# A change to a kernel

A Trainium2 kernel in raw Bass. Each change is traced through the code before it is run; then its result is given, and at the end why.

## The inputs

From the reference program:

~~~python
kernel_name = 'mk_macaron_d1_jaxref_r4_6a38c8'
~~~

The reference program's inputs, by name, type and shape:

~~~text
L0_attn_resid: float32 [2, 1024, 1024]
L0_attn_Wq: float32 [1024, 1024]
L0_attn_Wk: float32 [1024, 256]
L0_attn_Wv: float32 [1024, 256]
L0_attn_Wo: float32 [1024, 1024]
L0_ffn_gate_w: float32 [8, 1024]
L0_ffn_base_w: float32 [1024, 1024]
L0_ffn_base_b: float32 [1024]
L0_ffn_lora_A: float32 [8, 16, 1024]
L0_ffn_lora_B: float32 [8, 1024, 16]
~~~

## The kernel

This version passes the check below. Parts that the changes do not touch are left out, as marked.

~~~python
from contextlib import ExitStack
import numpy as np
import concourse.bass as bass
from concourse import mybir
F32 = mybir.dt.float32
F32R = mybir.dt.float32r
BF16 = mybir.dt.bfloat16
U32 = mybir.dt.uint32
ALU = mybir.AluOpType
ACT = mybir.ActivationFunctionType
P = 128
B, T, D = 2, 1024, 1024
N = B * T
KC = D // P
NT = N // P
HALF = 512
NH, NKV, DH = 32, 8, 32
G = NH // NKV
NG = B * NKV
E, R = 8, 16
ER = E * R
WIDE = D + ER + E
# ... lines 23 to 28 stand in the diff
    return pe.matmul(out, stat_lo, mov_hi, start=False, stop=stop)
def wait_apart(eng, sem, value, passed):
    eng.wait_ge(sem, value)
    eng.sem_inc(passed, 1)
def ffn_weights(nc, ctx, name):
    def pair(n, shape):
        return [ctx.enter_context(nc.sbuf_tensor(f"{name}_{n}_{part}", shape, F32R)) for part in ("hi", "lo")]
    return {"wt": pair("wt", [P, KC, WIDE]),
            "bt": pair("bt", [P, D])}
def flat(tile):
    return tile[:, :, :].rearrange("p c n -> p (c n)") if len(tile.shape) == 3 else tile[:, :]
def ffn_stage(nc, name, x_src, x_dst, base_b, consts, ident, chunk_loaded, prep=None, attn=None):
    RAW = 3
    WARM = 16
    PIECE = KC * D // NT
    with ExitStack() as ctx:
        def sb(n, shape, dt):
            return ctx.enter_context(nc.sbuf_tensor(f"{name}_{n}", shape, dt))
        def sem(n):
            return ctx.enter_context(nc.semaphore(f"{name}_{n}"))
        fw = ffn_weights(nc, ctx, name)
        (wt_hi, wt_lo), (bt_hi, bt_lo) = fw["wt"], fw["bt"]
        if prep:
            early = prep["early"]
            raw = flat(early)
# ... lines 54 to 65 left out
        hT_hi = sb("hT_hi", [P, 2, KC, P], F32R)
        hT_lo = sb("hT_lo", [P, 2, KC, P], F32R)
# ... lines 68 to 88 left out
        ps = attn["ps"] if attn else ctx.enter_context(nc.psum_tensor(f"{name}_ps", [P, 8, HALF], F32))
        hT_ps = ps[:, 0:2, :].rearrange("p a (c n) -> p (a c) n", n=P)
        PARTS = [slice(0, 400), slice(400, 800), slice(800, D)]
        def part_ps(part, par):
            return ps[:, 2 + part + (par if part == 2 else 0), 0:PARTS[part].stop - PARTS[part].start]
        def gl_ps(par, a, z):
            at = D - PARTS[2].start
# ... lines 96 to 127 left out
        passed = sem("passed")
# ... lines 129 to 163 left out
        def load_ctx(eng, t, par):
            for part, src in enumerate((attn["ctx_hi"], attn["ctx_lo"])):
                eng.dma_start(ctxT[par][:, part, :, :].bitcast(F32), src[bass.ds(t, 1), :, :, :].rearrange("t c p n -> p (t c) n")).then_inc(ctx_loaded[par], 16)
# ... lines 167 to 180 left out
        def _(sp):
            if prep:
                sp.dma_start(ident[:], consts["identity"]).then_inc(ident_loaded, 16)
            load_x(sp, 0, 0)
            if attn:
                load_ctx(sp, 2, 0)
                load_x(sp, 1, 1)
                sp.dma_start(expert[:], consts["expert"]).then_inc(const_loaded, 16)
            if prep:
                for c in range(KC + 1):
# ... lines 191 to 200 left out
                    if c == 3:
                        sp.dma_start(expert[:], consts["expert"]).then_inc(const_loaded, 16)
# ... lines 203 to 235 left out
            for s in range(4):
                sp.wait_ge(stored[s], 16 * (NT // 4) + (16 if s == 3 else 0))
            if prep:
                sp.wait_ge(copy_stored, 16 * (1 + NT))
        @block.gpsimd
        def _(pool):
            pool.memset(eps[:], EPS).then_inc(eps_set, 1)
            pool.sem_inc(stored[3], 16)
# ... lines 244 to 246 left out
            with pool.Fori(0, NT // 4, 1) as i:
                for u in range(4):
                    pool.wait_ge(h_ready, 4 * i + u + 1)
                    pool.tensor_tensor(x_ring[:, u, :], x_ring[:, u, :], half_bias[:], ALU.add).then_inc(bias_added, 1)
# ... lines 251 to 255 left out
        def _(pe):
            pe.sem_inc(ffn_added, 3)
            pe.sem_inc(low_turned, 1)
            pe.sem_inc(lowT_lo_done, 1)
            pe.sem_inc(ffn_done, 1)
            if attn:
                pe.sem_inc(wo_added, 2)
                pe.sem_inc(wo_done, 2)
                for loaded in ctx_loaded:
                    pe.sem_inc(loaded, 32)
            if prep:
                pe.sem_inc(wq_lo_done, 2)
# ... lines 268 to 271 left out
            def turn_h(t):
# ... lines 273 to 277 left out
                for c in range(KC):
                    last = pe.transpose(hT_ps[:, c, :], h[:, c * P:(c + 1) * P], ident[:])
                last.then_inc(h_turned, 1)
            def base(t, par, part, landing=False):
# ... lines 282 to 289 left out
                for c in range(KC):
                    if landing:
                        pe.wait_ge(w_lo_done, c + 1)
                    last = split_products(pe, out, hT_hi[:, par, c, :], hT_lo[:, par, c, :],
                                          wt_hi[:, c, cols], wt_lo[:, c, cols], c == 0, part == 2 and c == KC - 1)
                if part == 2:
                    last.then_inc(gl_done, 1)
            def pair_chunk(t, c, parts):
                pe.wait_ge(hT_lo_done, t + 1)
                pe.wait_ge(w_lo_done, c + 1)
                for part in parts:
                    cols = slice(PARTS[part].start, WIDE if part == 2 else PARTS[part].stop)
                    last = split_products(pe, pair_ps[t][part], hT_hi[:, t, c, :], hT_lo[:, t, c, :],
                                          wt_hi[:, c, cols], wt_lo[:, c, cols], c == 0, part == 2 and c == KC - 1)
                    if part == 2 and c == KC - 1:
                        last.then_inc(gl_done, 1)
# ... lines 306 to 316 left out
            def project(t, u, banks, added):
                par = u % 2
                pe.wait_ge(ctx_loaded[par], 32 * (t // 2) + 32)
                for half in range(2):
# ... lines 321 to 323 left out
                    for c in range(KC):
                        last = split_products(pe, banks[:, half, :], ctxT[par][:, 0, c, :], ctxT[par][:, 1, c, :],
                                              wo_hi[:, c, cols], wo_lo[:, c, cols], c == 0, c == KC - 1)
                    last.then_inc(wo_done, 1)
# ... lines 328 to 381 left out
        def _(act):
            def high_weight(c):
                act.wait_ge(chunk_loaded[c], 16)
                if c < KC:
                    act.activation(wt_hi[:, c, :], raw_view(c), ACT.Copy, scale=0.5).then_inc(w_hi_done, 1)
                else:
                    act.activation(bt_hi[:], raw_view(c)[:, 0:D], ACT.Copy, scale=2.0).then_inc(w_hi_done, 1)
            def gap_exp(t):
                act.wait_ge(route, ROUTE * t + 3)
                act.activation(expgap[:], gap[:], ACT.Exp, scale=2.0).then_inc(exp_done, 1)
# ... lines 392 to 397 left out
            def high_hT(t, par):
                act.wait_ge(h_turned, t + 1)
                act.activation(hT_hi[:, par, :, :], hT_ps, ACT.Copy).then_inc(hT_hi_done, 1)
# ... lines 401 to 404 left out
            def high_landed(c):
                act.wait_ge(chunk_loaded[c], 32)
                if c < KC:
                    act.activation(wt_hi[:, c, :], wt_lo[:, c, :].bitcast(F32), ACT.Copy, scale=0.5).then_inc(w_hi_done, 1)
                else:
                    act.activation(bt_hi[:], bt_lo[:].bitcast(F32), ACT.Copy, scale=2.0).then_inc(w_hi_done, 1)
# ... lines 411 to 457 left out
        def _(dve):
# ... lines 459 to 466 left out
            def moments(i, t, u):
# ... lines 468 to 472 left out
                for half in range(2):
                    dve.bn_stats(stats[:, half, :], x[:, half * HALF:(half + 1) * HALF]).then_inc(ln_step, 1)
                wait_apart(dve, ln_step, 4 * t + 2, passed)
# ... lines 476 to 486 left out
            def routing(t, par):
                logits = gl_ps(par, ER, ER + E)
                wait_apart(dve, gl_done, t + 1, passed)
                dve.max(top[:], logits).then_inc(route, 1)
                wait_apart(dve, route, ROUTE * t + 1, passed)
# ... lines 492 to 496 left out
                dve.tensor_scalar(onep[:], expgap[:], 1.0, None, ALU.add).then_inc(route, 1)
# ... lines 498 to 505 left out
                dve.tensor_tensor(w_full[:, :, 0], wf1[:], wf2[:], ALU.add).then_inc(route, 1)
# ... lines 507 to 511 left out
            def add_projection(i, t, u, banks=wo_ps):
                x_wait(dve, i, u)
                for half in range(2):
                    cols = slice(half * HALF, (half + 1) * HALF)
                    dve.wait_ge(wo_done, 2 * t + half + 1)
                    dve.tensor_tensor(x_ring[:, u % 4, cols], banks[:, half, :], x_ring[:, u % 4, cols],
                                      ALU.add).then_inc(wo_added, 1)
            def early_norm(j):
                tile = early[:, j, :]
                dve.wait_ge(early_loaded, 16 * (j + 1))
                for half in range(2):
                    dve.bn_stats(early_stats[:, half, :], tile[:, half * HALF:(half + 1) * HALF]).then_inc(early_step, 1)
                wait_apart(dve, early_step, 4 * j + 2, passed)
# ... lines 525 to 532 left out
            def low_landed(c):
                dve.wait_ge(w_hi_done, c + 1)
                lo, hi, scale = (wt_lo[:, c, :], wt_hi[:, c, :], 0.5) if c < KC else (bt_lo[:], bt_hi[:], 2.0)
                dve.scalar_tensor_tensor(lo, lo.bitcast(F32), scale, hi.bitcast(F32), ALU.mult, ALU.subtract).then_inc(w_lo_done, 1)
# ... lines 537 to 542 left out
            def add_ffn(t, u):
                dve.wait_ge(bias_added, t + 1)
                dve.wait_ge(gl_done, t + 1)
                dve.tensor_tensor(x_ring[:, u, PARTS[2]], part_ps(2, u % 2), x_ring[:, u, PARTS[2]],
                                  ALU.add).then_inc(last_added, 1)
                for part, cols in enumerate(PARTS):
# ... lines 549 to 551 left out
                    dve.tensor_tensor(x_ring[:, u, cols], added_ps(part, t, u % 2), x_ring[:, u, cols],
                                      ALU.add).then_inc(ffn_added, 1)
# ... lines 554 to 603 left out
def qkv_stage(nc, x_src, wq, early, w, consts, ident, scr):
    NCH = T // HALF
    TC = HALF // P
    KV = NKV * DH
    WRAW = 4
    NO = KC + KV // P
    with ExitStack() as ctx:
        def sb(n, shape, dt):
            return ctx.enter_context(nc.sbuf_tensor(f"qkv_{n}", shape, dt))
        def sem(n):
            return ctx.enter_context(nc.semaphore(f"qkv_{n}"))
# ... lines 615 to 617 left out
        wkv_raw = sb("wkv_raw", [P, WRAW, 2 * KV], F32)
        hT_hi = sb("hT_hi", [P, NCH, KC, HALF], F32R)
        hT_lo = sb("hT_lo", [P, NCH, KC, HALF], F32R)
# ... lines 621 to 627 left out
        cos = sb("cos", [P, T], F32)
        sin = sb("sin", [P, T], F32)
        rot = early[:, 3, :].rearrange("p (a n) -> p a n", n=HALF)
        rope = sb("rope", [P, 2, HALF], F32)
        rope_hi = sb("rope_hi", [P, 2, HALF], F32R)
        rope_lo = sb("rope_lo", [P, 2, HALF], F32R)
        v_out = sb("v_out", [P, 2, KV], F32)
        ps = ctx.enter_context(nc.psum_tensor("qkv_ps", [P, 8, HALF], F32))
        turned_ps = [ps[:, 2 * i:2 * i + 2, :].rearrange("p a (c n) -> p (a c) n", n=P) for i in range(2)]
        wkv_loaded = [sem(f"wkv_loaded{s}") for s in range(WRAW)]
        x_loaded = [sem(f"x_loaded{s}") for s in range(2)]
        passed = sem("passed")
# ... lines 640 to 643 left out
        wkv_lo_done = sem("wkv_lo_done")
        ln_step = sem("ln_step")
        std_ready = sem("std_ready")
        h_ready = sem("h_ready")
        h_turned = sem("h_turned")
        hT_hi_done = sem("hT_hi_done")
        hT_lo_done = sem("hT_lo_done")
# ... lines 651 to 656 stand in the diff
        lo_done = sem("lo_done")
        out_stored = [sem(f"out_stored{s}") for s in range(2)]
# ... lines 659 to 664 stand in the diff
            with eng.Fori(0, B - 1, 1) as b:
                for ch in range(NCH):
                    step(b, ch, True)
            for ch in range(NCH):
                step(B - 1, ch, ch + 1 < NCH)
        @block.sync
        def _(sp):
            def load_x(t, slot):
                sp.wait_ge(h_ready, t + 1)
                sp.dma_start(x_ring[:, slot, :], x_src[bass.ds(t * P, P), :]).then_inc(x_loaded[slot], 16)
            sp.dma_start(cos[:], consts["rope_cos"]).then_inc(const_loaded, 16)
            sp.dma_start(sin[:], consts["rope_sin"]).then_inc(const_loaded, 16)
            for j in range(KC):
                if j >= WRAW:
                    sp.wait_ge(wkv_lo_done, j - WRAW + 1)
# ... lines 680 to 688 stand in the diff
            pe.sem_inc(ln_step, 4 * TC)
            pe.sem_inc(std_ready, TC)
# ... lines 691 to 696 stand in the diff
            for first_free in (hT_lo_done, h_turned, v_done, ln_step):
                pe.sem_inc(first_free, 1)
            for first_free in out_stored + v_stored:
                pe.sem_inc(first_free, 16)
            def turn_h(b, t, first_tiles=False):
                tile = b * (NCH * TC) + t
                pe.wait_ge(h_ready, tile + 3)
                if not first_tiles:
                    pe.wait_ge(hT_lo_done, tile + 1)
                elif t:
                    pe.wait_ge(hT_lo_done, t)
                hT_ps = turned_ps[t % 2 if first_tiles else 0]
                rows = early[:, t, :] if first_tiles else h
# ... lines 710 to 715 stand in the diff
                pe.wait_ge(hT_lo_done, b * (NCH * TC) + ((ch + 1) * TC + 1))
                for o in range(NO):
                    g = ch * NO + o
                    if o == KC:
                        pe.wait_ge(wkv_lo_done, KC)
# ... lines 721 to 730 stand in the diff
                    t = ch * TC + s
                    pe.wait_ge(v_copied, b * (NCH * TC) + (t + 1))
                    for c in range(KC):
                        tok = slice(s * P, (s + 1) * P)
                        last = split_products(pe, ps[:, 6 + t % 2, 0:KV], hT_hi[:, ch, c, tok], hT_lo[:, ch, c, tok],
                                              wkv_hi[:, c, KV:2 * KV], wkv_lo[:, c, KV:2 * KV], c == 0, c == KC - 1)
                    last.then_inc(v_done, 1)
            run_chunks(pe, step)
        @block.scalar
        def _(act):
            def deviation(b, t):
                act.wait_ge(ln_step, b * (4 * NCH * TC) + (4 * t + 4))
                act.activation(std[:], mv[:, 1:2], ACT.Sqrt, bias=eps[:, 0:1]).then_inc(std_ready, 1)
            def high_hT(b, t, early=False):
                tile = b * (NCH * TC) + t
                act.wait_ge(h_turned, tile + 2)
                act.activation(hT_hi[:, (t // TC) % NCH, :, (t % TC) * P:(t % TC + 1) * P],
                               turned_ps[t % 2 if early else 0], ACT.Copy).then_inc(hT_hi_done, 1)
            def high_out(b, g):
                act.wait_ge(rope_done, b * (NCH * NO) + (g + 3))
                act.wait_ge(out_stored[g % 2], b * (NCH * NO * 16) + (g // 2) * 32 + 16)
                act.activation(rope_hi[:, g % 2, :], rope[:, g % 2, :], ACT.Copy).then_inc(hi_done, 1)
            def store_out(b, g):
                ch, o = g // NO, g % NO
                cols = slice(ch * HALF, (ch + 1) * HALF)
                act.wait_ge(hi_done, b * (NCH * NO) + (g + 1))
                act.wait_ge(lo_done, b * (NCH * NO) + (g + 3))
                for part, buf in enumerate((rope_hi, rope_lo)):
                    q_group = scr[("q_hi", "q_lo")[part]][bass.ds(b * NKV + o % KC, 1), ch, :, :]
                    rows = q_group.rearrange("n r t -> (n r) t") if o < KC \
                        else k_rows[part][bass.ds(b * KV + (o - KC) * P, P), cols]
                    act.dma_start(rows, buf[:, g % 2, :].bitcast(F32)).then_inc(out_stored[g % 2], 16)
            def store_v(b, t):
                act.wait_ge(v_copied, b * (NCH * TC) + (t + 3))
                dst = scr["v"][bass.ds(b * NKV, NKV), t * P:(t + 1) * P, :].rearrange("n t d -> t n d")
                act.dma_start(dst, v_out[:, t % 2, :].rearrange("p (n d) -> p n d", d=DH)).then_inc(v_stored[t % 2], 16)
# ... lines 767 to 769 left out
            for j in range(KC):
                act.wait_ge(wkv_loaded[j % WRAW], 32 * (j // WRAW + 1))
                act.activation(wkv_hi[:, j, :], wkv_raw[:, j % WRAW, :], ACT.Copy).then_inc(wkv_hi_done, 1)
            def step(b, ch, more):
                act.wait_ge(v_done, b * (NCH * TC) + (ch * TC + 1))
                for o in range(NO):
                    g = ch * NO + o
                    if more and o % 2 == 0 and o // 2 < TC:
                        deviation(b, (ch + 1) * TC + o // 2)
# ... lines 779 to 782 left out
                    if more and o % 2 == 1 and o // 2 < TC:
                        high_hT(b, (ch + 1) * TC + o // 2)
                for s in range(TC):
                    t = ch * TC + s
                    act.wait_ge(v_done, b * (NCH * TC) + (t + 2))
                    act.wait_ge(v_stored[t % 2], b * (NCH * TC * 8) + (t // 2) * 16 + 16)
                    act.activation(v_out[:, t % 2, :], ps[:, 6 + t % 2, 0:KV], ACT.Copy).then_inc(v_copied, 1)
                    if s == 0:
                        high_out(b, ch * NO + NO - 1)
                    elif s < 3:
                        store_out(b, ch * NO + NO - 3 + s)
                    store_v(b, t)
            run_chunks(act, step)
            for s in range(2):
                act.wait_ge(out_stored[s], B * NCH * NO * 16 + 16)
                act.wait_ge(v_stored[s], B * NCH * TC * 8 + 16)
        @block.gpsimd
        def _(pool):
            pool.memset(eps[:], EPS).then_inc(eps_set, 1)
            for j in range(KC):
# ... lines 803 to 808 stand in the diff
                pool.tensor_tensor(rope_lo[:, g % 2, :], rope[:, g % 2, :], rope_hi[:, g % 2, :].bitcast(F32),
                                   ALU.subtract).then_inc(lo_done, 1)
            with pool.Fori(0, B, 1) as b:
                for g in range(NCH * NO):
                    cols = slice((g // NO) * HALF, (g // NO + 1) * HALF)
                    pool.wait_ge(swapped, b * (NCH * NO) + (g + 1))
                    pool.tensor_tensor(rot[:, g % 2, :], rot[:, g % 2, :], sin[:, cols], ALU.mult).then_inc(sin_done, 1)
                    if g % NO >= 1:
                        low_part(b, g - 1)
                    if g % NO == NO - 1:
                        low_part(b, g)
        @block.vector
        def _(dve):
            def moments(b, t):
                dve.wait_ge(x_loaded[t % 2], b * (NCH * TC * 8) + 16 * (t // 2 + 1))
                dve.wait_ge(ln_step, 4 * (b * (NCH * TC) + t) + 1)
                for half in range(2):
                    dve.bn_stats(stats[:, half, :], x_ring[:, t % 2, half * HALF:(half + 1) * HALF]).then_inc(ln_step, 1)
                dve.wait_ge(h_ready, b * (NCH * TC) + (t + 2))
                wait_apart(dve, ln_step, 4 * (b * (NCH * TC) + t) + 3, passed)
                dve.bn_aggr(mv[:], stats[:, :, :].rearrange("p a b -> p (a b)")).then_inc(ln_step, 1)
            def normalize(b, t):
                tile = b * (NCH * TC) + t
# ... lines 832 to 836 left out
            def low_hT(b, t, early=False):
                hT_ps = turned_ps[t % 2 if early else 0]
                at = (slice(None), (t // TC) % NCH, slice(None), slice((t % TC) * P, (t % TC + 1) * P))
                dve.wait_ge(hT_hi_done, b * (NCH * TC) + (t + 1))
                dve.tensor_tensor(hT_lo[at], hT_ps, hT_hi[at].bitcast(F32), ALU.subtract).then_inc(hT_lo_done, 1)
            def rope_sum(b, g):
# ... lines 843 to 848 stand in the diff
            dve.wait_ge(const_loaded, CONSTS)
            def step(b, ch, more):
                cols = slice(ch * HALF, (ch + 1) * HALF)
                for o in range(NO):
                    g = ch * NO + o
                    bank = ps[:, 2 + g % 4, :]
# ... lines 855 to 860 stand in the diff
                    dve.wait_ge(lo_done, b * (NCH * NO) + (g + 1))
                    dve.tensor_tensor(rope[:, g % 2, :], bank, cos[:, cols], ALU.mult).then_inc(cos_done, 1)
                    if o >= 1:
                        rope_sum(b, g - 1)
                    if more and o % 2 == 1 and o // 2 < TC:
                        low_hT(b, (ch + 1) * TC + o // 2)
# ... lines 867 to 881 stand in the diff
    PIECE = KC * D // NG
    ROW_LOADS = 2 * 16
    SCALE = float(DH) ** -0.5
    with ExitStack() as ctx:
        def sb(n, shape, dt):
            return ctx.enter_context(nc.sbuf_tensor(f"at_{n}", shape, dt))
        def sem(n):
            return ctx.enter_context(nc.semaphore(f"at_{n}"))
        qs = sb("qs", [KROWS + 2, RING, 2, G, HALF], F32R)
        ks = sb("ks", [KROWS + 2, RING, T], F32R)
        vs = sb("vs", [P, RING, NQ, DH], F32)
        ones = sb("ones", [P, DH], F32)
        probs = sb("probs", [P, PROBS, G, HALF], F32)
        row_max = sb("row_max", [P, 2, G, QH], F32)
        part_max = sb("part_max", [P, G, QH], F32)
        neg_hi = sb("neg_hi", [G * QH, 2, P], F32R)
        neg_lo = sb("neg_lo", [G * QH, 2, P], F32R)
        added = sb("added", [P, G, HALF], F32)
        score_mask = sb("score_mask", [P, MASK], F32)
        sums = sb("sums", [P, HALF], F32)
        sumT = sb("sumT", [P, HALF // DH, DH], F32)
        recipT = sb("recipT", [P, HALF // DH, 1], F32)
        recip = sb("recip", [P, HALF], F32)
        ctxn = sb("ctxn", [P, 2, HALF], F32)
        ctx_hi = sb("ctx_hi", [P, 2, HALF], F32R)
        ctx_lo = sb("ctx_lo", [P, 2, HALF], F32R)
        wo_raw = sb("wo_raw", [P, PIECE], F32)
        slot_ps = [ps[:, b, :] for b in range(SLOTS)]
        score_ps = [ps[:, SLOTS + b, :] for b in range(BANKS)]
        ctx_ps = ps[:, 6, :]
        sum_ps = ps[:, 7, :]
        stacks_loaded = [sem(f"stacks_loaded{r}") for r in range(RING)]
# ... lines 914 to 919 stand in the diff
        wo_lo_done = sem("wo_lo_done")
        ctx_loaded = sem("ctx_loaded")
        projected = sem("projected")
        slot_filled = sem("slot_filled")
        slot_read = sem("slot_read")
# ... lines 925 to 940 left out
        units = [(half, j) for half in range(2) for j in range(QH * (half + 1))]
        NU = len(units)
        LAST = {QH - 1: 0, NU - 1: 1}
        def queries(u):
# ... lines 945 to 956 stand in the diff
        done, at = 0.0, 0
        for it, wgt in zip(first, weight):
            while at < NU - 1 and sum(room[:at + 1]) / sum(room) < (done + wgt / 2) / sum(weight):
                at += 1
            places[at].append(it)
            done += wgt
# ... lines 963 to 969 stand in the diff
                return [(0, TURN_B)] if u == 0 else []
            start = sum(len(pl) for pl in places[:u])
            return [(start + x, it) for x, it in enumerate(places[u])]
        def portions(u, items):
            n = len(items)
            return [items[n * g // G:n * (g + 1) // G] for g in range(G)]
        def position(item, more):
            return next(p for u in range(NU) for p, it in place_items(u, more) if it == item)
# ... lines 978 to 981 left out
        q_src = [scr[k].rearrange("n h (g d) t -> n d (h g) t", d=DH) for k in ("q_hi", "q_lo")]
        def wo_piece(part, n):
            return flat(wo[part])[:, bass.ds(n * PIECE, PIECE)]
        def first_step_over(n):
            return not isinstance(n, int) or n > 0
# ... lines 987 to 996 left out
        def _(sp):
            sp.dma_start(score_mask[:, MASK - P:MASK], consts["score_mask"]).then_inc(const_loaded, 16)
# ... lines 999 to 1003 left out
            def load_k(n, nm, loaded):
                for row, part in enumerate(("k_hi", "k_lo", "k_hi")):
                    sp.dma_start(ks[row * DH:(row + 1) * DH, nm, :].bitcast(F32),
                                 scr[part][bass.ds(n, 1), :, :].rearrange("n d t -> (n d) t")).then_inc(loaded, 16)
            def load_v(n, nm):
                sp.dma_start(vs[:, nm, :, :],
                             scr["v"][bass.ds(n, 1), :, :].rearrange("n (j p) d -> p (n j) d", p=P)).then_inc(stacks_loaded[nm], 16)
            def load(n, nm):
                load_q(n, nm, slice(0, 2 * G), stacks_loaded[nm])
                load_k(n, nm, stacks_loaded[nm])
                load_v(n, nm)
            def load_rows(nm, half, q):
                sp.wait_ge(slot_read, q + (SLOTS + 1))
                for row, src in enumerate((neg_hi, neg_lo)):
                    dst = qs[KROWS + row:KROWS + row + 1, nm, half, :, :].rearrange("p g t -> p (g t)")
                    sp.dma_start(dst.bitcast(F32), src[:, half, :].bitcast(F32)).then_inc(rows_loaded[half], 16)
            def load_ctx(t):
                for part, name in enumerate(("ctx_hi", "ctx_lo")):
                    sp.dma_start(first_ctx[:, part, :, :].bitcast(F32), scr[name][t].rearrange("c p n -> p c n")).then_inc(ctx_loaded, 16)
            def store(n, half):
                sp.wait_ge(clo_done, 2 * n + (half + 3))
                b, kv = n // NKV, n % NKV
# ... lines 1026 to 1037 stand in the diff
                    sp.wait_ge(unit_done, NU * n + PROBS)
                    load(n + 2, (nm + 2) % RING)
                sp.wait_ge(wo_lo_done, n + 1)
                sp.dma_start(wo_raw[:], wo_src[:, bass.ds(n * PIECE, PIECE)]).then_inc(wo_loaded, 16)
                if not more:
                    for half in range(2):
                        sp.wait_ge(ctx_stored[half], 32 * NKV + 16)
                    load_ctx(0)
                if more:
                    load_rows((nm + 1) % RING, 0, SEQ * n + (PRE + position(("turn", 0), more)))
# ... lines 1048 to 1058 left out
        def _(pool):
            pool.memset(ones[:], 1.0).then_inc(const_ready, 1)
            pool.memset(score_mask[:, 0:MASK - P], 0.0).then_inc(const_ready, 1)
            pool.sem_inc(clo_done, 2)
            pool.sem_inc(wo_lo_done, 1)
            def mask(n, u):
                tile = probs[:, u % PROBS, :, 0:P]
                wait_apart(pool, exp_done, NU * G * n + (G * (u + 1) + BANKS), passed)
                pool.affine_select(out=tile, in_=tile, compare_op=ALU.is_ge, fill=0.0, base=0,
                                   pattern=[[0, G], [1, P]], channel_multiplier=-1).then_inc(mask_done, 1)
# ... lines 1069 to 1076 left out
            def add(n, u):
                pool.wait_ge(exp_done, NU * G * n + (G * (u + 1) + BANKS))
                if u == ADDED[1]:
                    pool.wait_ge(unit_done, NU * n + (PROBS + SUMMED + 1 - NU))
                    first = probs[:, ADDED[0] % PROBS, :, :]
                else:
                    pool.wait_ge(added_done, (len(ADDED) - 1) * n + (u - ADDED[1]))
                    first = added[:]
                pool.tensor_tensor(added[:], first, probs[:, u % PROBS, :, :], ALU.add).then_inc(added_done, 1)
# ... lines 1086 to 1113 left out
        def _(pe):
            for count, start in ((slot_read, SLOTS), (exp_done, BANKS), (unit_done, PROBS), (sum_copied, 1), (sum_turned, 1), (recipT_done, 1),
                                 (ctx_copied, 1), (recip_done, 1), (mult_done, 1), (rows_loaded[0], 16),
                                 (rows_loaded[1], 16), (ctx_stored[0], 16), (ctx_stored[1], 16)):
                pe.sem_inc(count, start)
            pe.sem_inc(stacks_loaded[0], 3 * 16)
            pe.wait_ge(const_ready, 3)
            pe.wait_ge(const_loaded, 16)
            def slot_item(it, nm, q, slot, all_read=False):
                pe.wait_ge(slot_read, q + (SLOTS if all_read else 1))
                out = slot_ps[slot]
                if it[0] == "turn":
                    pe.transpose(out[0:G * QH, 0:P], row_max[:, it[1], :, :].rearrange("p g q -> p (g q)"),
                                 ident[:]).then_inc(slot_filled, 1)
                    return
                _, i, g, c = it
                keys = row_keys(i, c)
                pe.matmul(out[:, 0:keys], qs[0:KROWS, nm, i // QH, g, (i % QH) * P:(i % QH + 1) * P],
                          ks[0:KROWS, nm, c * HALF:c * HALF + keys], start=True, stop=True).then_inc(slot_filled, 1)
            def scores(n, nm, u, g):
# ... lines 1134 to 1137 left out
                pe.wait_ge(exp_done, NU * G * n + (u * G + g + 1))
                pe.matmul(score_ps[(u * G + g) % BANKS][:, 0:z - a], ks[:, nm, j * P:(j + 1) * P], qs[:, nm, half, g, a - half * HALF:z - half * HALF],
                          start=True, stop=True).then_inc(scores_done, 1)
            def products(n, nm, u):
                half, j = units[u]
                a, z = queries(u)
                at = slice(a - half * HALF, z - half * HALF)
                if u in diagonal:
                    pe.wait_ge(mask_done, len(diagonal) * n + (diagonal.index(u) + 1))
                else:
                    pe.wait_ge(exp_done, NU * G * n + (G * (u + 1) + BANKS))
                if j == 0:
                    pe.wait_ge(ctx_copied, 2 * n + (half + 1))
                for g in range(G):
                    last = pe.matmul(ctx_ps[g * DH:(g + 1) * DH, at], vs[:, nm, j, :], probs[:, u % PROBS, g, 0:z - a],
# ... lines 1153 to 1156 left out
                if u not in ADDED:
                    for g in range(G):
                        last = pe.matmul(sum_ps[g * DH:(g + 1) * DH, at], ones[:], probs[:, u % PROBS, g, 0:z - a],
                                         start=first_sum, stop=u in LAST)
                if u == SUMMED:
                    pe.wait_ge(added_done, (len(ADDED) - 1) * (n + 1))
# ... lines 1163 to 1176 stand in the diff
                    a = ahead(n, nm, u, more)
                    def slot_items(g):
                        for p, it in portion[g]:
                            if it == first[0]:
                                pe.wait_ge(stacks_loaded[(nm + 1) % RING], turns * LOADS + LOADS)
                            slot_item(it, (nm + 1) % RING, SEQ * n + (PRE + p), (PRE + SEQ * nm + p) % SLOTS, not more)
                    for g in range(G):
# ... lines 1184 to 1190 left out
            pe.wait_ge(exp_done, NU * G * NG + BANKS)
            pe.wait_ge(slot_read, SEQ * (NG - 1) + (PRE + LAST_ITEMS + SLOTS))
            for half in range(2):
                cols = slice(half * HALF, (half + 1) * HALF)
                for c in range(KC):
                    last = split_products(pe, ps[:, 2 + half, :], first_ctx[:, 0, c, :], first_ctx[:, 1, c, :],
                                          wo[0][:, c, cols], wo[1][:, c, cols], c == 0, c == KC - 1)
            last.then_inc(projected, 1)
        @block.scalar
        def _(act):
            def negative(n, half, q, slot):
                act.wait_ge(slot_filled, q + 1)
                act.wait_ge(rows_loaded[half], ROW_LOADS * n + 16)
                act.activation(neg_hi[:, half, :], slot_ps[slot][0:G * QH, 0:P], ACT.Copy, scale=-1.0).then_inc(neg_hi_done, 1)
            def exps(n, u, g):
# ... lines 1206 to 1210 left out
                act.wait_ge(scores_done, NU * G * n + (u * G + g + 1))
                act.activation(probs[:, u % PROBS, g, 0:z - a], score_ps[(u * G + g) % BANKS][:, 0:z - a], ACT.Exp,
                               scale=SCALE).then_inc(exp_done, 1)
            def copy_chunk(n, half):
                act.wait_ge(unit_done, NU * n + (PROBS + (QH, NU)[half]))
# ... lines 1216 to 1218 left out
                act.activation(sums[:], sum_ps, ACT.Copy).then_inc(sum_copied, 1)
            def high(n, half):
                act.wait_ge(mult_done, 2 * n + (half + 2))
                act.wait_ge(ctx_stored[half], 32 * n + 16)
                act.activation(ctx_hi[:, half, :], ctxn[:, half, :], ACT.Copy).then_inc(chi_done, 1)
# ... lines 1224 to 1230 stand in the diff
            def step(n, nm, _, more):
                for u in range(NU):
                    portion = portions(u, place_items(u, more))
                    a = ahead(n, nm, u, more)
                    for g in range(G):
                        if a:
                            exps(a[0], a[2], g)
                        for p, it in portion[g]:
                            if it[0] == "turn":
                                negative(n if it[1] else n + 1, it[1], SEQ * n + (PRE + p), (PRE + SEQ * nm + p) % SLOTS)
# ... lines 1241 to 1251 left out
        def _(dve):
            dve.memset(ks[KROWS:KROWS + 2, :, :].bitcast(F32), 1.0).then_inc(const_ready, 1)
            dve.wait_ge(const_loaded, 16)
            dve.wait_ge(const_ready, 3)
            def slot_item(it, n, q, slot):
                if it[0] == "turn":
                    dve.wait_ge(neg_hi_done, 2 * n + (it[1] + 1))
# ... lines 1259 to 1277 stand in the diff
                wait_apart(dve, sum_copied, chunk + 1, passed)
                dve.transpose(sumT[:].rearrange("p c n -> p (c n)"), sums[:]).then_inc(sum_turned, 1)
                dve.wait_ge(recip_done, chunk)
                dve.wait_ge(sum_turned, chunk + 1)
                dve.reciprocal(recipT[:], sumT[:, :, 0:1]).then_inc(recipT_done, 1)
# ... lines 1283 to 1290 stand in the diff
                        slot_item(it, n if it == TURN_B else n + 1, SEQ * n + (PRE + p), (PRE + SEQ * nm + p) % SLOTS)
                    if first_step_over(n) and u == 1:
                        reciprocal(n - 1, 1)
                    if u == 5:
                        reciprocal(n, 0)
            steps(dve, step)
            reciprocal(NG - 1, 1)
def build(nc, ins, consts, out):
    x = ins["L0_attn_resid"].rearrange("b t d -> (b t) d")
    y = out.rearrange("b t d -> (b t) d")
    raw = {k: ins[k] for k in ("ffn_w", "ffn_bt")}
    base_b = ins["L0_ffn_base_b"]
    attn_w = {k: ins["L0_attn_" + k] for k in ("Wk", "Wv")}
    x1 = nc.dram_tensor("x1", (N, D), F32).ap()
# ... lines 1305 to 1311 stand in the diff
    chunk_loaded = [whole.enter_context(nc.semaphore(f"chunk_loaded{c}")) for c in range(KC + 1)]
    with ExitStack() as ctx:
        wq = [ctx.enter_context(nc.sbuf_tensor(f"wq_{part}", [P, KC, D], F32R)) for part in ("hi", "lo")]
        early = ctx.enter_context(nc.sbuf_tensor("early", [P, 4, D], F32))
        ffn_stage(nc, "f1", x, x1, base_b, consts, ident, chunk_loaded, prep={"wq": wq, "early": early, "Wq": ins["L0_attn_Wq"], "copy": copy, **raw})
        qkv_stage(nc, x1, wq, early, attn_w, consts, ident, scr)
    with ExitStack() as ctx:
        wo = [ctx.enter_context(nc.sbuf_tensor(f"wo_{part}", [P, KC, D], F32R)) for part in ("hi", "lo")]
        first_ctx = ctx.enter_context(nc.sbuf_tensor("first_ctx", [P, 2, KC, P], F32R))
        ps = ctx.enter_context(nc.psum_tensor("ps", [P, 8, HALF], F32))
        attention_stage(nc, consts, ident, scr, wo, ins["wo_rows"], first_ctx, ps)
        ffn_stage(nc, "f2", x1, y, base_b, consts, ident, chunk_loaded,
                  attn={"wo": wo, "first_ctx": first_ctx, "ps": ps, "ffn_w": copy["wt"], "ffn_bt": copy["bt"],
                        "ctx_hi": scr["ctx_hi"], "ctx_lo": scr["ctx_lo"]})
    whole.close()
def shape_constants():
    f = np.float32
    idx = np.arange(0, DH, 2, dtype=f) / f(DH)
# ... lines 1330 to 1350 left out
def kernel(**inputs):
# ... lines 1352 to 1354 left out
    arrays, ins, consts = {}, {}, {}
# ... lines 1356 to 1364 left out
~~~

## The check

Each version is built for the chip and then run in the instruction-level simulator with its race detector on. The run must end, and the outputs must be finite and agree with the reference within bounds. A version can fail by a data race, a semaphore race, a deadlock, NaN or inf, wrong values, a read of memory that it has not written, or a refusal by the build. The simulator fills memory that was never written with NaN and refuses most reads of bytes that still belong to an earlier tile.

## Change 1, to the kernel above

~~~diff
--- before.py
+++ after.py
@@ -23,6 +23,23 @@
 EPS = 1e-5
 ROUTE = 10
 NEG = -1.0e30
+NQ = T // P
+QH = NQ // 2
+KROWS = 3 * DH
+ROWS = [("row", i, g, c) for i in range(NQ) for c in range(i // QH + 1) for g in range(G)]
+MASK = HALF + P
+def row_keys(i, c):
+    return min(HALF, (i + 1) * P - c * HALF)
+def row_maximum(dve, item, src, score_mask, row_max, part_max):
+    _, i, g, c = item
+    keys = row_keys(i, c)
+    half, tile = i // QH, i % QH
+    own = slice(tile, tile + 1)
+    whole = c == half
+    return dve.tensor_tensor_reduce(out=src[:, 0:keys], in0=src[:, 0:keys],
+                                    in1=score_mask[:, MASK - keys:MASK] if whole else score_mask[:, 0:keys],
+                                    scale=1.0, scalar=part_max[:, g, own] if c else -3.0e38, op0=ALU.add, op1=ALU.max,
+                                    accum_out=row_max[:, half, g, own] if whole else part_max[:, g, own])
 def split_products(pe, out, stat_hi, stat_lo, mov_hi, mov_lo, start, stop):
     pe.matmul(out, stat_hi, mov_hi, start=start, stop=False)
     pe.matmul(out, stat_hi, mov_lo, start=False, stop=False)
@@ -651,6 +668,12 @@
         proj_done = sem("proj_done")
         cos_done = sem("cos_done")
         swapped = sem("swapped")
+        mask_ready = sem("mask_ready")
+        mask_loaded = sem("mask_loaded")
+        row_stacks_loaded = sem("row_stacks_loaded")
+        row_filled = sem("row_filled")
+        row_read = sem("row_read")
+        maxima_stored = sem("maxima_stored")
         sin_done = sem("sin_done")
         rope_done = sem("rope_done")
         hi_done = sem("hi_done")
@@ -659,6 +682,17 @@
         v_done = sem("v_done")
         v_copied = sem("v_copied")
         v_stored = [sem(f"v_stored{s}") for s in range(2)]
+        q_stack = hT_hi[0:KROWS, 0, :, :]
+        k_stack = hT_lo[0:KROWS, 0, 0:NCH, :]
+        score_mask = flat(wkv_raw[:, 0:2, :])[:, 0:MASK]
+        row_max = wkv_raw[:, 2, 0:2 * G * QH].rearrange("p (h g q) -> p h g q", g=G, q=QH)
+        part_max = wkv_raw[:, 3, 0:G * QH].rearrange("p (g q) -> p g q", q=QH)
+        ROW_FROM, ROW_C, ROW_SLOTS = 2, 2, 2
+        PER_O = KC - ROW_C
+        def rows_of(b, ch, o):
+            if not isinstance(b, int) or ch + 1 < NCH or not ROW_FROM <= o < ROW_FROM + len(ROWS) // PER_O:
+                return []
+            return list(range((o - ROW_FROM) * PER_O, (o - ROW_FROM + 1) * PER_O))
         k_rows = scr["k_hi"].rearrange("n r t -> (n r) t"), scr["k_lo"].rearrange("n r t -> (n r) t")
         block = ctx.enter_context(nc.Block())
         def run_chunks(eng, step):
@@ -680,9 +714,21 @@
                 for cols, src in ((slice(0, KV), w["Wk"]), (slice(KV, 2 * KV), w["Wv"])):
                     sp.dma_start(wkv_raw[:, j % WRAW, cols], src[j * P:(j + 1) * P, :]).then_inc(wkv_loaded[j % WRAW], 16)
             sp.wait_ge(h_turned, TC + 1)
+            sp.wait_ge(wkv_lo_done, KC)
+            sp.dma_start(score_mask[:, HALF:MASK], consts["score_mask"]).then_inc(mask_loaded, 16)
             with sp.Fori(TC // 2, NT // 2, 1) as i:
                 for slot in range(2):
                     load_x(2 * i + slot, slot)
+            sp.wait_ge(v_done, (B * NCH - 1) * TC + 1)
+            for s in range(2):
+                sp.wait_ge(out_stored[s], NCH * NO * 16 + 16)
+            for row, (q_part, k_part) in enumerate((("q_hi", "k_hi"), ("q_hi", "k_lo"), ("q_lo", "k_hi"))):
+                at = slice(row * DH, (row + 1) * DH)
+                sp.dma_start(q_stack[at, :, :].bitcast(F32), scr[q_part][0].rearrange("h (g d) t -> d (h g) t", d=DH)).then_inc(row_stacks_loaded, 16)
+                sp.dma_start(k_stack[at, :, :].bitcast(F32), scr[k_part][0].rearrange("d (c t) -> d c t", c=NCH)).then_inc(row_stacks_loaded, 16)
+            sp.wait_ge(row_read, len(ROWS) + ROW_SLOTS)
+            sp.dma_start(scr["row_max"], row_max.rearrange("p h g q -> p (h g q)")).then_inc(maxima_stored, 16)
+            sp.wait_ge(maxima_stored, 16)
         @block.tensor
         def _(pe):
             pe.sem_inc(h_ready, 2 + TC)
@@ -691,6 +737,7 @@
             for loaded in x_loaded:
                 pe.sem_inc(loaded, 16 * TC // 2)
             pe.sem_inc(cos_done, 4)
+            pe.sem_inc(row_read, ROW_SLOTS)
             pe.sem_inc(rope_done, 2)
             pe.sem_inc(lo_done, 2)
             pe.sem_inc(v_copied, 2)
@@ -710,6 +757,14 @@
                 for c in range(KC):
                     last = pe.transpose(hT_ps[:, c, :], rows[:, c * P:(c + 1) * P], ident[:])
                 last.then_inc(h_turned, 1)
+            def row(r):
+                _, i, g, c = ROWS[r]
+                keys = row_keys(i, c)
+                if r == 0:
+                    pe.wait_ge(row_stacks_loaded, 6 * 16)
+                pe.wait_ge(row_read, r + 1)
+                pe.matmul(ps[:, r % ROW_SLOTS, 0:keys], q_stack[:, i // QH * G + g, (i % QH) * P:(i % QH + 1) * P],
+                          k_stack[:, c, 0:keys], start=True, stop=True).then_inc(row_filled, 1)
             for t in range(TC):
                 turn_h(0, t, first_tiles=True)
             def step(b, ch, more):
@@ -721,10 +776,14 @@
                     pe.wait_ge(cos_done, b * (NCH * NO) + (g + 1))
                     wh, wl = (wq_hi, wq_lo) if o < KC else (wkv_hi, wkv_lo)
                     cols = slice((o % KC) * P, (o % KC + 1) * P)
+                    own = rows_of(b, ch, o)
                     for c in range(KC):
                         last = split_products(pe, ps[:, 2 + g % 4, :], wh[:, c, cols], wl[:, c, cols],
                                               hT_hi[:, ch, c, :], hT_lo[:, ch, c, :], c == 0, c == KC - 1)
-                    last.then_inc(proj_done, 1)
+                        if c == KC - 1:
+                            last.then_inc(proj_done, 1)
+                        if own and c >= ROW_C:
+                            row(own[c - ROW_C])
                     if more and o % 2 == 1 and o // 2 < TC:
                         turn_h(b, (ch + 1) * TC + o // 2)
                 for s in range(TC):
@@ -803,6 +862,8 @@
                 pool.wait_ge(wkv_hi_done, j + 1)
                 pool.tensor_tensor(wkv_lo[:, j, :], wkv_raw[:, j % WRAW, :], wkv_hi[:, j, :].bitcast(F32),
                                    ALU.subtract).then_inc(wkv_lo_done, 1)
+            pool.wait_ge(wkv_lo_done, KC)
+            pool.memset(score_mask[:, 0:HALF], 0.0).then_inc(mask_ready, 1)
             pool.wait_ge(const_loaded, CONSTS)
             def low_part(b, g):
                 pool.wait_ge(hi_done, b * (NCH * NO) + (g + 1))
@@ -843,6 +904,14 @@
                 dve.wait_ge(sin_done, b * (NCH * NO) + (g + 1))
                 dve.wait_ge(cos_done, b * (NCH * NO) + (g + 5))
                 dve.tensor_tensor(rope[:, g % 2, :], rope[:, g % 2, :], rot[:, g % 2, :], ALU.add).then_inc(rope_done, 1)
+            def row(r):
+                if r == 0:
+                    dve.wait_ge(mask_ready, 1)
+                    dve.wait_ge(mask_loaded, 16)
+                if ROWS[r][3]:
+                    dve.wait_ge(row_read, r - G + 1 + ROW_SLOTS)
+                wait_apart(dve, row_filled, r + 1, passed)
+                row_maximum(dve, ROWS[r], ps[:, r % ROW_SLOTS, :], score_mask, row_max, part_max).then_inc(row_read, 1)
             swap = [(i + DH // 2) % DH for i in range(DH)]
             for t in range(TC):
                 low_hT(0, t, early=True)
@@ -855,6 +924,8 @@
                     if more and o % 2 == 0 and o // 2 < TC:
                         moments(b, (ch + 1) * TC + o // 2)
                         normalize(b, (ch + 1) * TC + o // 2)
+                    for r in rows_of(b, ch, o):
+                        row(r)
                     dve.wait_ge(proj_done, b * (NCH * NO) + (g + 1))
                     wait_apart(dve, rope_done, b * (NCH * NO) + (g + 1), passed)
                     dve.stream_shuffle(rot[:, g % 2, :], bank, swap).then_inc(swapped, 1)
@@ -867,15 +938,11 @@
                 rope_sum(b, ch * NO + NO - 1)
             run_chunks(dve, step)
 def attention_stage(nc, consts, ident, scr, wo, wo_src, first_ctx, ps):
-    NQ = T // P
-    QH = NQ // 2
     RING = 3
     SLOTS = 3
     BANKS = 3
     PROBS = 4
     AHEAD = 2
-    KROWS = 3 * DH
-    MASK = HALF + P
     ADDED = range(4, 8)
     SUMMED = 10
     LOADS = 7 * 16
@@ -914,6 +981,7 @@
         passed = sem("passed")
         const_loaded = sem("const_loaded")
         const_ready = sem("const_ready")
+        maxima_loaded = sem("maxima_loaded")
         early_loaded = sem("early_loaded")
         wo_loaded = sem("wo_loaded")
         wo_hi_done = sem("wo_hi_done")
@@ -945,12 +1013,9 @@
             half, j = units[u]
             return max(half * HALF, j * P), (half + 1) * HALF
         diagonal = [u for u in range(NU) if queries(u)[0] == units[u][1] * P]
-        rows = [("row", i, g, c) for i in range(NQ) for c in range(i // QH + 1) for g in range(G)]
         at_a = QH * G + G
-        first = rows[:at_a] + [("turn", 0)] + rows[at_a:]
+        first = ROWS[:at_a] + [("turn", 0)] + ROWS[at_a:]
         TURN_B = ("turn", 1)
-        def row_keys(i, c):
-            return min(HALF, (i + 1) * P - c * HALF)
         weight = [row_keys(it[1], it[3]) + 800 if it[0] == "row" else 900 for it in first]
         room = [queries(u)[1] - queries(u)[0] + 1200 for u in range(NU)]
         places = [[] for _ in range(NU)]
@@ -963,7 +1028,7 @@
         assert len(places[0]) >= SLOTS
         places[0].insert(SLOTS - 1, TURN_B)
         SEQ = len(first) + 1
-        PRE = len(first)
+        PRE = 1
         LAST_ITEMS = 1
         def place_items(u, more):
             if not more:
@@ -1026,12 +1091,13 @@
                 for buf, name in ((ctx_hi, "ctx_hi"), (ctx_lo, "ctx_lo")):
                     dst = scr[name][bass.ds(b * NQ + half * QH, QH), bass.ds(kv, 1), :, :].rearrange("t k p n -> p (t k) n")
                     sp.dma_start(dst, buf[:, half, :].bitcast(F32).rearrange("p (t n) -> p t n", n=P)).then_inc(ctx_stored[half], 16)
+            sp.dma_start(row_max[:, :, :, :].rearrange("p h g q -> p (h g q)"), scr["row_max"]).then_inc(maxima_loaded, 16)
             load_k(0, 0, early_loaded)
             load_q(0, 0, slice(0, G), early_loaded)
             load_q(0, 0, slice(G, 2 * G), stacks_loaded[0])
             load_v(0, 0)
             load(1, 1)
-            load_rows(0, 0, at_a)
+            load_rows(0, 0, 0)
             def step(n, nm, _, more):
                 load_rows(nm, 1, SEQ * n + (PRE + position(TURN_B, more)))
                 if more >= 2:
@@ -1163,14 +1229,13 @@
                     for g in range(G):
                         last = pe.matmul(sum_ps[g * DH:(g + 1) * DH, :], ones[:], added[:, g, :], start=False, stop=False)
                 last.then_inc(unit_done, 1)
+            pe.wait_ge(maxima_loaded, 16)
+            slot_item(("turn", 0), 0, 0, 0)
             pe.wait_ge(early_loaded, 6 * 16)
-            for q, it in enumerate(first):
-                if q == QH * G:
-                    pe.wait_ge(stacks_loaded[0], LOADS)
-                slot_item(it, 0, q, q % SLOTS)
             for u in range(AHEAD):
                 for g in range(G):
                     scores(0, 0, u, g)
+            pe.wait_ge(stacks_loaded[0], LOADS)
             def step(n, nm, turns, more):
                 for u in range(NU):
                     portion = portions(u, place_items(u, more))
@@ -1224,7 +1289,7 @@
             def high_wo(n):
                 act.wait_ge(wo_loaded, 16 * n + 16)
                 act.activation(wo_piece(0, n), wo_raw[:], ACT.Copy).then_inc(wo_hi_done, 1)
-            negative(0, 0, at_a, at_a % SLOTS)
+            negative(0, 0, 0, 0)
             for u in range(AHEAD):
                 for g in range(G):
                     exps(0, u, g)
@@ -1259,19 +1324,10 @@
                     dve.scalar_tensor_tensor(neg_lo[:, it[1], :], slot_ps[slot][0:G * QH, 0:P], -1.0,
                                              neg_hi[:, it[1], :].bitcast(F32), ALU.mult, ALU.subtract).then_inc(slot_read, 1)
                     return
-                _, i, g, c = it
-                keys = row_keys(i, c)
-                src = slot_ps[slot][:, 0:keys]
-                half, tile = i // QH, i % QH
-                own = slice(tile, tile + 1)
-                whole = c == half
-                mask = score_mask[:, MASK - keys:MASK] if whole else score_mask[:, 0:keys]
-                out = row_max[:, half, g, own] if whole else part_max[:, g, own]
-                if c:
+                if it[3]:
                     dve.wait_ge(slot_read, q + (SLOTS - G + 1))
                 wait_apart(dve, slot_filled, q + 1, passed)
-                dve.tensor_tensor_reduce(out=src, in0=src, in1=mask, scale=1.0, scalar=part_max[:, g, own] if c else -3.0e38,
-                                         op0=ALU.add, op1=ALU.max, accum_out=out).then_inc(slot_read, 1)
+                row_maximum(dve, it, slot_ps[slot], score_mask, row_max, part_max).then_inc(slot_read, 1)
             def reciprocal(n, half):
                 chunk = 2 * n + (half + 1)
                 dve.wait_ge(recipT_done, chunk)
@@ -1283,8 +1339,7 @@
                 dve.wait_ge(mult_done, chunk)
                 wait_apart(dve, recipT_done, chunk + 1, passed)
                 dve.transpose(recip[:], recipT[:].broadcast_to([P, HALF // DH, DH])).then_inc(recip_done, 1)
-            for q, it in enumerate(first):
-                slot_item(it, 0, q, q % SLOTS)
+            slot_item(("turn", 0), 0, 0, 0)
             def step(n, nm, _, more):
                 for u in range(NU):
                     for p, it in place_items(u, more):
@@ -1305,7 +1360,7 @@
     scr = {k: nc.dram_tensor(f"scr_{k}", shape, dt).ap() for k, shape, dt in (
         ("q_hi", (NG, T // HALF, G * DH, HALF), F32), ("q_lo", (NG, T // HALF, G * DH, HALF), F32),
         ("k_hi", (NG, DH, T), F32), ("k_lo", (NG, DH, T), F32), ("v", (NG, T, DH), F32),
-        ("ctx_hi", (NT, NKV, P, P), F32), ("ctx_lo", (NT, NKV, P, P), F32))}
+        ("ctx_hi", (NT, NKV, P, P), F32), ("ctx_lo", (NT, NKV, P, P), F32), ("row_max", (P, 2 * G * QH), F32))}
     copy = {k: nc.dram_tensor(f"copy_{k}", shape, F32).ap() for k, shape in (("wt", (KC, P, WIDE)), ("bt", (P, D)))}
     whole = ExitStack()
     ident = whole.enter_context(nc.sbuf_tensor("ident", [P, P], F32))
~~~

### Trace

1. Inventory, in diff order.
- Module level: `NQ, QH, KROWS, ROWS, MASK, row_keys` and `row_maximum` are hoisted.
- qkv semaphores: six new ones, `mask_ready`, `mask_loaded`, `row_stacks_loaded`, `row_filled`, `row_read`, `maxima_stored`.
- qkv views: `q_stack` and `k_stack` over chunk 0 of `hT_hi`/`hT_lo`; `score_mask`, `row_max`, `part_max` over `wkv_raw`; `rows_of`.
- qkv SP: a mask load, six stack loads, and a store to `scr["row_max"]`.
- qkv PE: `row(r)` into PSUM banks 0 and 1, between projection products.
- qkv Pool: a memset of the mask's zero part.
- qkv DVE: `row(r)` before each `proj_done` wait.
- Attention: `PRE` 49 to 1, a new `maxima_loaded`, the 49-item prologue cut to one `turn`, the `stacks_loaded[0]` wait moved, `load_rows(0, 0, 0)`, `negative(0, 0, 0, 0)`.
- `build`: DRAM `row_max` of (P, 32).

2. Row distribution. `ROWS` has 4·1·4 + 4·2·4 = 48 entries. `PER_O` = 8−2 = 6 and 48//6 = 8, so `rows_of` is nonempty for o = 2..9, with `NO` = 10. It gives 0..5 at o=2, 18..23 at o=5, 42..47 at o=9. PE takes `own[c - ROW_C]` for c = 2..7, six items. `b` is an int only in the tail of `run_chunks`, and `ch + 1 < NCH` leaves only step(1, 1). PE and DVE use the same function, so both issue 48 rows.

3. Is chunk 0 of `hT_hi` and `hT_lo` dead when SP overwrites it? SP waits `v_done` for (2·2−1)·4+1 = 13. PE starts it at 1, and the V products of (0,0), (0,1), (1,0) add 12. Projections of (1,0) precede those V products, and the Trainium skill's TensorE page says MATMULs complete in program order. ACT and DVE touched chunk 0 earlier, and PE passed `hT_lo_done` before reading it. Step(1,1) has more=False and uses chunk 1 only. Nothing else touches these bytes.

4. Has the DRAM source landed? SP waits `out_stored[s]` for 20·16+16 = 336. Each g adds 32 to its parity, ten g per batch: 320 plus the start of 16. Could a batch-1 DMA fill the count in place of a late batch-0 one? `high_out` for batch 1, g=0 waits 1·320+0+16 = 336 before its store can be issued, and g=1 likewise on the other parity. Thus 336 means exactly batch 0, as the DMA page's shared-semaphore warning requires. `q_hi[0]` is group o=0 and `k_hi[0]` the first rows of o=8, both batch 0.

5. Stack shapes. `scr[q][0]` is [2, 128, 512]; "h (g d) t -> d (h g) t" gives [32, 8, 512], h stride being four g strides, so the merge holds. K becomes [32, 2, 512]. Three row groups fill partitions 0..95, six DMAs, 96 counts; PE waits `6 * 16` at r=0. The pairing is hi·hi, hi·lo, lo·hi, with K parts in the order `load_k` uses. Index `i // QH * G + g` is the same half-by-group layout. Bytes are stored F32R results, bitcast both ways.

6. `wkv_raw` reuse. The mask is flat columns 0..639: slot 0 plus 128 columns of slot 1. `row_max` is slot 2 columns 0..31, `part_max` slot 3 columns 0..15. SP and Pool both wait `wkv_lo_done` for 8; each lo step waited `wkv_hi_done`, so ACT has read too. Pool's memset writes 0..511, the DMA 512..639, disjoint. DVE waits `mask_ready` 1 and `mask_loaded` 16 at r=0, which also orders its writes to slots 2 and 3 behind Pool. Every mask byte read, 0:keys or 640−keys:640, is written.

7. PSUM. Rows use `ps[:, r % 2, ...]`; projections use banks 2..5, V banks 6..7. The last users of banks 0..1 are transposes read by ACT and DVE; PE opens step(1,1) behind `hT_lo_done` 8+8+1 = 17, sixteen tiles plus the start. PE row r waits `row_read` r+1, start 2: rows up to r−2 read, the last user of that bank. At r=2 it is 3, at r=25 it is 26, at r=47 it is 48. DVE on row r and PE on r+1 are in different banks. A row's `start=True` clears only its own bank's bits, so the open projection group keeps its sum.

8. Same-engine hazard on DVE: `part_max` is used as a pointer scalar. For c=1, r=20 (i=4, g=0), the producer is r=16; the wait is 20−4+1+2 = 19 and row 16's completion brings `row_read` to 2+17 = 19. At r=47: 46, row 43 gives 46. Columns of `part_max` and `row_max` are each written once, so no other overlap arises.

9. Could the interleaving deadlock? At o=2 PE's row 0 needs the SP loads, which need only earlier work. Row 5 needs DVE through row 3; DVE reaches rows of o after finishing `proj_done` of o−1, already raised. The o=1 tail needs Pool and ACT on g−1 and g−2, which do not wait on rows. PE's `cos_done` wait lets it run four g ahead. `proj_done` is raised at c=7 before row 5, and DVE asks for it after row 5. SP's `row_read` wait is 50 = 48+2, reached. No cycle forms.

10. SP's early additions: the wait for `wkv_lo_done` sits before x tiles 4..15, but the weight preparation does not need those tiles. The final store follows all row writes and is waited on by `maxima_stored` before the block ends.

11. Attention numbering. Item 0 is turn 0 in slot 0. PE waits `maxima_loaded` 16, then `slot_read` ≥ 1. ACT `negative(0,0,0,0)` waits `slot_filled` 1, DVE waits `neg_hi_done` 1, then raises `slot_read` to 4. `load_rows(0,0,0)` waits 0+4. Step 0 starts at q=1, slot 1; `TURN_B` sits at p=2, q=3, slot 0, waiting `slot_read` 4: item 0 was read. SEQ stays 50; since SEQ·3 is a multiple of 3, `SEQ * nm` keeps slots aligned. The final wait is 750+1+1+3 = 755, matching 752 items plus 3.

12. Are `row_max` bytes safe? `TURN_B` of n=0 reads half 1, loaded by the same DMA PE waited for. Rows of n=1 overwrite half 0 after DVE went through turn 0, hence after PE's read and the DMA. Half-1 rows come after DVE consumed `TURN_B`.

13. The moved `stacks_loaded[0]` wait: the prologue scores cover u=0,1, both half 0, using `qs` entries 0..3 and `ks`, all under `early_loaded` 96. The upper half of `qs` and `vs` are first used in step 0, after the wait for 112 = 48+48+16. The wait on rows 96..97 inside `scores` is in left-out lines 1134 to 1137, which the diff does not alter.

14. Operands: `row_maximum` takes one PSUM and one SBUF tensor, writes fp32, and accumulates to [P,1] in SBUF, within the one-PSUM-input rule. Names dropped from attention exist at module level. SBUF does not grow.

15. Weighing: no fault was found. The riskiest access is the stack load into chunk 0 of `hT_hi`/`hT_lo`, closed by `sp.wait_ge(v_done, (B * NCH - 1) * TC + 1)` and, for its source, by the `out_stored` wait at 336. Remaining risk lies in unseen lines. The forecast is a pass.

Verdict before the run: it passes the check (chance of passing: 88 in 100).

### Result

The version deadlocked.

~~~text
DeadlockException: Deadlock detected!
simulate(): machine quiescent with 7 timeline(s) still parked — deadlock:
  Core 0: PE waits for SP, SP waits for DVE, DVE waits for PE.
  The program has branches, so an instruction said to be still to come may never run.
  Core 0: PE is stuck at I-3362 (EventSemaphore, just before kernel.py:766): qkv_row_stacks_loaded (Sem172) is 0 and must be >= 96. SP I-2825 (DMACopy, kernel.py:727) would add 16, but comes 8 instructions after I-15984, where SP is stuck; 5 more instructions would add to it.
  Core 0: SP is stuck at I-15984 (FusedRegOps, just before kernel.py:708): qkv_h_ready (Sem163) is 12 and must be >= 13. DVE I-5251 (TensorScalarPtr, kernel.py:897) adds 1 on each pass of its loop, and DVE is stuck in that loop at I-5435; 11 more instructions would add to it.
  Core 0: DVE is stuck at I-5435 (EventSemaphore, just before kernel.py:39): qkv_row_filled (Sem173) is 0 and must be >= 1. PE I-3363 (Matmult, kernel.py:766) would add 1, but comes 1 instruction after I-3362, where PE is stuck; 95 more instructions would add to it.
  Core 0: ACT is stuck at I-4772 (EventSemaphore, just before kernel.py:811): qkv_rope_done (Sem177) is 13 and must be >= 14. DVE I-5266 (TensorTensor, kernel.py:906) adds 1 on each pass of its loop, and DVE is stuck in that loop at I-5435; 39 more instructions would add to it.
  ... the rest is left out
~~~

## Trying a fix

PE's I-3363 and 95 more would add to `qkv_row_filled`: 96 row matmuls, twice the 48 of `ROWS`. DVE's `qkv_h_ready` of 12 is the start 6 plus tiles 4 to 9, so DVE stands at (0, 1), o=2, inside its loop. Hence `isinstance(b, int)` in `rows_of` also holds for the index of `Fori(0, B - 1, 1)`, and rows enter batch 0. There PE wants `row_stacks_loaded` 96. SP must first load tile 12, which needs `h_ready` 13, tile 10 normalized by DVE; DVE waits for row 0 from PE. ACT's `rope_done` 13 is a consequence. The rest of the message is cut. A repair must put rows only in the final step, whatever type `b` has. `more` is false only there, and both callers hold it.

~~~diff
--- before.py
+++ after.py
@@ -690,6 +690,6 @@
         ROW_FROM, ROW_C, ROW_SLOTS = 2, 2, 2
         PER_O = KC - ROW_C
-        def rows_of(b, ch, o):
-            if not isinstance(b, int) or ch + 1 < NCH or not ROW_FROM <= o < ROW_FROM + len(ROWS) // PER_O:
+        def rows_of(more, o):
+            if more or not ROW_FROM <= o < ROW_FROM + len(ROWS) // PER_O:
                 return []
             return list(range((o - ROW_FROM) * PER_O, (o - ROW_FROM + 1) * PER_O))
@@ -777,5 +777,5 @@
                     wh, wl = (wq_hi, wq_lo) if o < KC else (wkv_hi, wkv_lo)
                     cols = slice((o % KC) * P, (o % KC + 1) * P)
-                    own = rows_of(b, ch, o)
+                    own = rows_of(more, o)
                     for c in range(KC):
                         last = split_products(pe, ps[:, 2 + g % 4, :], wh[:, c, cols], wl[:, c, cols],
@@ -925,5 +925,5 @@
                         moments(b, (ch + 1) * TC + o // 2)
                         normalize(b, (ch + 1) * TC + o // 2)
-                    for r in rows_of(b, ch, o):
+                    for r in rows_of(more, o):
                         row(r)
                     dve.wait_ge(proj_done, b * (NCH * NO) + (g + 1))
~~~

The loop passes `True` for `more`, and only step(1, 1) passes a false value, so PE and DVE issue 48 rows once, after all x tiles and the 12 V products SP counts to reach `v_done` 13. `row_read` then ends at 50, as SP expects. No semaphore or buffer is added. The remaining risk is a fault that the deadlock hid, in the stack reuse or in attention's renumbering with `PRE = 1`; recounting both found none. Chance of passing: 88 in 100.

The patched version passed the check.

The pass confirms that confining the rows to the call with a false `more` removes the deadlock, and that the stack reuse and `PRE = 1` hid no fault that the check finds. It does not show what type the one-trip `Fori` yields, and the patched version was not run on a chip. The patch cures the fault: no wait is added and no part of the change is given up. `first_step_over` also tests the type, but adds `n > 0` for an int.

## Why change 1 failed

The rule comes from the code: an increment that a wait needs must be reachable without passing that wait. Rows placed in batch 0 break it, because the SP loads that feed them stand behind x tiles and V products of later steps. Before the change `step` issued no rows, so this test on the type of `b` did not exist. The failing version's waits would hang a chip too (not run).

The trace in hindsight. Step 2 went wrong: "`b` is an int only in the tail of `run_chunks`". It took the type of a `Fori` variable for granted, though a one-trip range, `Fori(0, B - 1, 1)` with B = 2, was printed and nothing printed established what it yields. Its close, "both issue 48 rows", is false too for the failing version. The robust question was what follows if the body passes the test: `ch + 1 < NCH` does not exclude chunk 1 of batch 0. SP's stack loads stand after `with sp.Fori(TC // 2, NT // 2, 1)` and after a wait for `v_done` 13, so rows in batch 0 can never be fed. Meanwhile `more`, already passed to `step`, separates the cases without any type.

Step 9's "No cycle forms" inherited the error: it tried only the tail, where "SP loads, which need only earlier work" holds. Steps 7 and 8, the "50 = 48+2" of step 9 and step 10's "The final store follows all row writes" likewise count one set of 48 rows; they hold for the tail placement, which the patched version has, but not for the failing program. Step 15's forecast fell with them.

To carry over. When new work is meant for one pass only and is selected by the Python type of a loop variable, check what the builder yields for that trip count, one trip above all, and trace the waits as if the work were emitted in the loop body too.
